# A change to a kernel

A Trainium2 kernel in Tile. Each change is traced through the code before it is run; then its result is given, and at the end why.

## The inputs

The reference program's inputs, by name, type and shape:

~~~text
x: float32 [12500, 128]
src: int32 [212500]
dst: int32 [212500]
edge_weight: float32 [212500]
L0_gnn_W1: float32 [128, 64]
L0_gnn_a_src1: float32 [64]
L0_gnn_a_dst1: float32 [64]
L0_gnn_b1: float32 [64]
L0_gnn_W2: float32 [64, 128]
L0_gnn_a_src2: float32 [128]
L0_gnn_a_dst2: float32 [128]
L0_gnn_b2: float32 [128]
L1_gnn_Wq: float32 [128, 128]
L1_gnn_bq: float32 [128]
L1_gnn_Wk: float32 [128, 128]
L1_gnn_bk: float32 [128]
L1_gnn_Wv: float32 [128, 128]
L1_gnn_bv: float32 [128]
L1_gnn_Wskip: float32 [128, 128]
L1_gnn_bskip: float32 [128]
L1_gnn_Wo: float32 [128, 128]
L1_gnn_bo: float32 [128]
L1_gnn_g1: float32 [128]
L1_gnn_b1: float32 [128]
L1_gnn_Wf1: float32 [128, 512]
L1_gnn_bf1: float32 [512]
L1_gnn_Wf2: float32 [512, 128]
L1_gnn_bf2: float32 [128]
L1_gnn_g2: float32 [128]
L1_gnn_b2: float32 [128]
L2_gnn_Wm: float32 [257, 128]
L2_gnn_bm: float32 [128]
L2_gnn_W1: float32 [256, 128]
L2_gnn_b1: float32 [128]
L2_gnn_W2: float32 [128, 128]
L2_gnn_b2: float32 [128]
~~~

## The kernel

This version passes the check below. Parts that the changes do not touch are left out, as marked.

~~~python
from contextlib import ExitStack
import concourse.bass as bass
import concourse.tile as tile
from concourse import mybir
from concourse.bass import ds
from concourse.masks import make_identity
from concourse._compat import with_exitstack
F32 = mybir.dt.float32
I32 = mybir.dt.int32
BF16 = mybir.dt.bfloat16
F8 = mybir.dt.float8e4
AF = mybir.ActivationFunctionType
# ... lines 13 to 17 left out
E = 212500
P = 128
T = (N + P - 1) // P
# ... lines 21 to 30 left out
NG = (U + GS - 1) // GS
# ... lines 32 to 42 left out
EP = max((U * (T - 1) + U + WF) * P + 1, CP * P)
GT = 7
XW = D + H
# ... lines 46 to 51 left out
def gnn_kernel(ctx, tc, a, out):
# ... lines 53 to 108 left out
    def psum(shape, tag, name):
        pool, banks = ps_now
        return pool.tile(shape, F32, tag=tag, name=name, bufs=banks[tag])
# ... lines 112 to 169 left out
    with tc.tile_pool(name="edges", bufs=1) as ep:
# ... lines 171 to 191 left out
        tail = lambda t: t[E:EP, :].rearrange("(p f) o -> p (f o)", p=1)
        SY.dma_start(tail(src_e), pad)
        SY.dma_start(tail(ew_e), pad)
# ... lines 195 to 198 left out
        SY.dma_start(tail(dst_e), pad2)
# ... lines 200 to 203 left out
        pf = psum([P, P], "mm", "pf")
# ... lines 205 to 208 left out
    with tc.If(r_unsorted > 0):
        sort_edges(tc, a, dram, psum, ident, None, src_e, ew_e, dst_e)
# ... lines 211 to 254 left out
    def chunks(out, x, on):
        o = out.rearrange("p (r b) -> p r b", b=RC)
        for b0 in range(0, RC, 4):
            n = min(4, RC - b0)
            px = psum([P, 4, P], "b", "px")
# ... lines 260 to 283 left out
    def prepared(wp):
# ... lines 285 to 296 left out
        before = dst_e[RC * P - 1:RC * P, :]
# ... lines 298 to 342 left out
        p2 = psum([P, P], "mm", "p2")
# ... lines 344 to 352 left out
        at = wp.tile([1, T], F32, name="at")
        V.scalar_tensor_tensor(at, flag, -float(2 * T), ord_, op0=ALU.mult, op1=ALU.add)
        V.tensor_scalar_add(at, at, float(2 * T - 1))
        yield
        pfl = psum([P, P], "mm", "pfl")
        PE.matmul(pfl[:, :T], ones[0:1, :], flag, start=True, stop=True)
        p3 = psum([P, P], "mm", "p3")
        PE.transpose(p3[:T, 0:1], at, ident[0:1, 0:1])
# ... lines 361 to 393 left out
    def before_gat1(dp, t0, x):
        at = slice(t0, t0 + GT)
        st = dp.tile([P, GT, V.BN_STATS_DIM], F32, name="st")
# ... lines 397 to 403 left out
        rs = RS[:, at]
# ... lines 405 to 407 left out
        V.scalar_tensor_tensor(NM[:, at], mv[:, :, 0], -1.0, rs, op0=ALU.mult, op1=ALU.mult)
        yield
        pm = psum([P, 512], "h", "pm")[:, :GT * (HID + 2)].rearrange("p (t c) -> p t c", t=GT)
        for j0, n in ((0, 4), (4, GT - 4)):
# ... lines 412 to 417 left out
            pt = psum([P, 4, P], "t", "pt")
# ... lines 419 to 430 left out
        V.tensor_copy(AM[:, at, :], pm[:, :, HID:])
        yield
        V.tensor_copy(r[:, :, HID + 1:], AM[:, at, 0:1])
# ... lines 434 to 448 left out
        gens, live, more, turn = iter(gens), [], True, 0
# ... lines 450 to 459 left out
    with tc.manual_schedule(), tc.tile_pool(name="prepared", bufs=1) as wp, \
            tc.tile_pool(name="before", bufs=3) as dp:
# ... lines 462 to 465 left out
        with tc.tile_pool(name="fold", bufs=1) as fp:
            for wx, rows_, cols, n in ((w1x, P, HID, "1"), (w2x, HID, D, "2")):
                pt = psum([P, P], "mm", "pt")
# ... lines 469 to 471 left out
                pv = psum([P, P], "mm", "pv")
                PE.matmul(pv[:rows_, :2], wt, avs[n], start=True, stop=True)
                V.tensor_copy(wx[:, cols:cols + 2], pv[:rows_, :2])
            pt = psum([P, P], "mm", "pt")
# ... lines 476 to 478 left out
            pv = psum([P, P], "mm", "pv")
            PE.matmul(pv, wt, wo, start=True, stop=True)
            V.tensor_add(wres, pv, ident)
            pv = psum([P, P], "mm", "pv")
# ... lines 483 to 490 left out
    with tc.tile_pool(name="prep", bufs=1) as pp:
        n_over = nc.values_load(NOV[0:1, 0:1], min_val=0, max_val=T)
        with tc.For_i(0, n_over) as i:
# ... lines 494 to 503 left out
            r0 = lower(pp, first, tg, P, "pa")
# ... lines 505 to 508 left out
            V.tensor_sub(dg, r1, r0)
            V.tensor_copy(ROWG[:, ds(t, 1)], r0)
            V.tensor_copy(DEGG[:, ds(t, 1)], dg)
            pt = psum([P, P], "mm", "pt")
# ... lines 513 to 520 left out
    def w_(shape, name, bufs=None):
        return work.tile(shape, F32, name=name, bufs=bufs)
    def norm(src, rs, nm):
        st = w_([P, V.BN_STATS_DIM], "st")
# ... lines 525 to 550 left out
    def transposed(src, cols=D):
        pt = psum([P, 512], "mm", "pt")
# ... lines 553 to 569 left out
    def gat_begin(t, hT, wx, c, table):
        pm = psum([P, 512], "mm", "pm")
# ... lines 572 to 604 left out
    def after_gat2(t, r, x):
# ... lines 606 to 612 left out
        pm = psum([P, 512], "mm", "pm")
# ... lines 614 to 632 left out
    def after_attn(t, r, x):
# ... lines 634 to 642 left out
        pt = psum([P, 512], "mm", "pt")
# ... lines 644 to 649 left out
        po = psum([P, 512], "mm", "po")[:, :D]
# ... lines 651 to 659 left out
        pt = psum([P, 512], "mm", "pt")
# ... lines 661 to 665 left out
        pf = psum([P, FF // P, P], "mm", "pf")
# ... lines 667 to 673 left out
        p2 = psum([P, 512], "mm", "p2")[:, :D]
# ... lines 675 to 688 left out
        pm = psum([P, 512], "mm", "pm")
# ... lines 690 to 694 left out
    def after_max(t, r, x):
        yield
        hT = yield from transposed(act_norm(t, x))
        pm = psum([P, 512], "mm", "pm")
# ... lines 699 to 708 left out
        ph = psum([P, 512], "mm", "ph")
# ... lines 710 to 715 left out
        pu = psum([P, 512], "mm", "pu")
# ... lines 717 to 740 left out
    def listed(table, c, begin, chunk, wid, ew=False, dt=F32):
        with tc.tile_pool(name="loop", bufs=1) as lp, tc.tile_pool(name="edge", bufs=1) as ed:
            acc = lp.tile([P, XW], F32, name="l_acc")
# ... lines 744 to 749 left out
            at = lp.tile([P, 1], F32, name="l_at")
# ... lines 751 to 753 left out
            st = {"acc": acc, "m": m, "s": s, "ad": adt, "q": qt, "q3": q3, "h": hr, "deg": deg, "ed": ed,
                  "res": res}
            n_over = nc.values_load(NOV[0:1, 0:1], min_val=0, max_val=T)
            with tc.For_i(0, n_over) as i:
# ... lines 758 to 760 left out
                V.tensor_copy(at, ROWG[:, ds(t, 1)])
                V.tensor_copy(deg, DEGG[:, ds(t, 1)])
                V.tensor_copy(rem, deg)
                with tc.For_i(0, n):
                    pos = lp.tile([P, K], F32, name="l_pos")
                    V.tensor_scalar(pos, jslot, at, float(E - 1), op0=ALU.add, op1=ALU.min)
# ... lines 767 to 790 left out
                    V.tensor_scalar_add(at, at, float(K))
# ... lines 792 to 794 left out
    def gat_listed(table, c):
        def begin(t, st):
            h, m, s, acc, ad, res = (st[k] for k in ("h", "m", "s", "acc", "ad", "res"))
            SY.dma_start(h[:, :c + 2], table[ds(t * P, P), :])
            V.tensor_copy(ad, AD[:, ds(t, 1)])
            V.tensor_copy(acc[:, :c], h[:, :c])
            V.memset(s[:, 0:1], 1.0)
            V.tensor_copy(m[:, 0:1], MX[:, ds(t, 1)])
            def end():
                V.tensor_copy(res[:, :c], acc[:, :c])
                V.tensor_copy(res[:, c:c + 1], s[:, 0:1])
            return end
        def chunk(g, mk, ng, st):
            m, s, acc, ad, ed = (st["m"][:, 0:1], st["s"][:, 0:1], st["acc"][:, :c], st["ad"],
# ... lines 809 to 819 left out
            ex = ed.tile([P, K], F32, name="ex")
# ... lines 821 to 830 left out
            V.scalar_tensor_tensor(acc, acc, corr, red[:, :c], op0=ALU.mult, op1=ALU.add)
        listed(table, c + 2, begin, chunk, c + 1)
    def attn_listed():
        def begin(t, st):
            SY.dma_start(st["q3"], tq[ds(t * P, P), :])
            joined(st["q"], st["q3"], D)
            V.memset(st["acc"], 0.0)
            V.memset(st["m"], -BIG)
            def end():
                V.tensor_copy(st["res"], st["acc"])
            return end
        def chunk(g, mk, ng, st):
            m, acc, q, ed = st["m"], st["acc"], st["q"], st["ed"]
# ... lines 844 to 863 left out
            a3 = acc.rearrange("p (h d) -> p h d", h=H)
            V.tensor_mul(a3, a3, corr.unsqueeze(2).to_broadcast([P, H, HV]))
            V.tensor_add(acc, acc, red)
        listed(tkv, D + XW, begin, chunk, XW)
    def plain_listed(table, c, init, ew, chunk):
        def begin(t, st):
            V.memset(st["acc"], init)
            def end():
                V.tensor_copy(st["res"][:, :D], st["acc"][:, :D])
# ... lines 873 to 876 left out
        listed(table, c, begin, whole, D + 1, ew=ew)
    def max_chunk(g, mk, ng, st):
        acc, ew, ed = st["acc"][:, :D], st["ew"], st["ed"]
        for j in range(K):
            V.scalar_tensor_tensor(g[:, j, :], st["ww"], ew[:, j:j + 1], g[:, j, :],
                                   op0=ALU.mult, op1=ALU.add)
        V.tensor_add(g, g, ng.unsqueeze(2).to_broadcast([P, K, D]))
        red = ed.tile([P, D], F32, name="red")
        V.reduce_max(red, over_slots(g), AX.X)
        V.tensor_max(acc, acc, red)
    def sum_chunk(g, mk, ng, st):
        acc, ed = st["acc"][:, :D], st["ed"]
        V.tensor_mul(g, g, mk.unsqueeze(2).to_broadcast([P, K, D]))
        red = ed.tile([P, D], F32, name="red")
        V.reduce_sum(red, over_slots(g), AX.X)
        V.tensor_add(acc, acc, red)
    def chunks_of(u):
        return min(U, CH - u * U)
    def groups_of(u):
        n = chunks_of(u)
        return [(c, min(GS, n - c)) for c in range(0, n, GS)]
    def by4(tag, name):
        return psum([P, 512], tag, name).rearrange("p (j e) -> p j e", e=P)
    def one_hot(out, pm):
        S.activation(out, pm[:, :out.shape[1], :], AF.Relu, scale=-1.0, bias=ones[:, 0:1],
                     saturate=False)
    def per_node(f, c, n):
        pm = by4("pm", "pm_st")
        PE.matmul(pm[:, :n, :].rearrange("p j e -> p (j e)"), NF, f[:, c * P:(c + n) * P],
                  start=True, stop=True)
        return pm
    def per_edge(f, c, n):
        pm = by4("pm", "pm_se")
        for j in range(n):
            PE.matmul(pm[:, j, :], f[:, (c + j) * P:(c + j + 1) * P], NF, start=True, stop=True)
        return pm
    RG = 4
    RU = RG * NG
    def last_rows(pool):
        tn_i = pool.tile([T, 1], I32, name="tn_i", bufs=1)
        V.tensor_scalar(tn_i, nid_i[:T, 0:1], -P, None, op0=ALU.mult)
        tn1 = pool.tile([T, 1], F32, name="tn1", bufs=1)
        V.tensor_copy(tn1, tn_i)
        yield
        n = 4 * P
        o1 = pool.tile([T, n], BF16, name="lo1", bufs=1)
        V.memset(o1, 1.0)
        for c0 in range(0, EW, n):
            n = min(n, EW - c0)
            rd_ = pool.tile([T, 4 * P + 1], F32, name="lrd")
            k = max(0, WB * P - c0)
            if k:
                V.memset(rd_[0:1, :k], -1.0)
            if k < n + 1:
                e0 = c0 + k - WB * P
                SY.dma_start(rd_[0:1, k:n + 1],
                             dst_e[e0:e0 + n + 1 - k, :].rearrange("(p f) o -> p (f o)", p=1))
            at1 = dst_e[(U - WB) * P + c0:(U - WB) * P + c0 + 1, :]
            SY.dma_start(rd_[1:, :n + 1],
                         bass.AP(at1.tensor, at1.offset, [[U * P, T - 1], [1, n + 1]]))
            for i in range(4):
                yield
            lst = pool.tile([T, 4 * P], F32, name="lst")[:, :n]
            V.tensor_tensor(lst, rd_[:, 1:n + 1], rd_[:, :n], ALU.not_equal)
            yield
            dl = pool.tile([T, 4 * P], F32, name="ldl")[:, :n]
            V.tensor_scalar(dl, rd_[:, :n], tn1, FAR, op0=ALU.add, op1=ALU.min)
            yield
            V.tensor_scalar(dl, dl, -1.0, -FAR, op0=ALU.max, op1=ALU.add)
            yield
            V.tensor_tensor(dl, dl, lst, ALU.mult)
            yield
            V.tensor_scalar_add(dl, dl, FAR)
            yield
            xb = pool.tile([T, 4 * P], BF16, name="lxb")[:, :n]
            S.copy(xb, dl)
            hi, lo = yield from square(pool, dl, [T, n], f"lq{n}")
            for k, y in enumerate((o1[:, :n], o1[:, :n], xb, hi, lo)):
                SY.dma_start(last_d[:, k, c0:c0 + n], y)
            yield
# ... lines 957 to 968 stand in the diff
            yield
        def x_load(self, t):
            if self.source is not None:
                self.x[t] = features(self.source, t, self.width)
            yield
        def gather(self, u, i):
            c, n = groups_of(u)[i]
            g = self.pool.tile([P, GS, self.wid], self.dt, name="g", bufs=self.bufs)
            for j in range(n):
                k = u * U + c + j
                GP.indirect_dma_start(
                    out=g[:, j, :], out_offset=None, in_=self.table,
                    in_offset=bass.IndirectOffsetOnAxis(ap=IDX[:, k:k + 1], axis=0))
            self.gs[u, i] = g
            yield
        def one_hots(self, u, name):
            return self.pool.tile([P, VW, P], F8, name=name)
        def node_hots(self, u):
            st = self.one_hots(u, "st")
            SY.dma_start(st.rearrange("p w n -> p (w n)"), st_d[u])
            return st
        def tile_load(self, t):
            if self.made:
                se = self.se[t] = self.one_hots(t, "se")
                SY.dma_start(se.rearrange("p w n -> p (w n)"), se_d[t])
            else:
                f = self.fa[t] = self.pool.tile([5, EW], BF16, name="fa")
                SY.dma_start(f, self.feats[t])
            yield
        def batches(self, t):
            ws = [w for w in range(VW) if 0 <= t * U + w - WB < CH]
            return [ws[i:i + 4] for i in range(0, len(ws), 4)]
# ... lines 1001 to 1008 stand in the diff
            elif b == 0:
                self.se[t] = self.one_hots(t, "se")
                if t in (0, T - 1):
                    V.memset(self.se[t], 0.0)
            if not self.made:
                pm = per_edge(self.fa[t], ws[0], len(ws))
            yield
            if not self.whole:
                se = self.se[t][:, at, :]
            if self.made:
                S.copy(se, self.se[t][:, at, :])
            else:
                one_hot(se, pm)
            if not self.whole and b == n - 1:
                SY.dma_start(se_d[t], self.se[t].rearrange("p w n -> p (w n)"))
            yield
            for j, w in enumerate(ws):
                x, i = self.rhs[t * U + w - WB]
                m = x.shape[2]
                PE.matmul(acc[:, :m], se[:, j, :], x[:, i, :], start=(b == 0 and j == 0),
# ... lines 1029 to 1035 stand in the diff
            r = yield from self.result(t, acc)
            yield
            yield from post(t, r, self.x.pop(t, None))
        def listed_too(self, t, r):
            w = self.wids
            V.copy_predicated(r[:, :w], FLAG[:, t:t + 1].to_broadcast([P, w]), self.gt[:, :w])
        def summed(self, acc, w):
            r = self.pool.tile([P, XW], F32, name="r")
            if self.whole:
                S.copy(r[:, :w], acc[:, :w])
                yield
            else:
                r3 = self.pool.tile([P, 2, XW], F32, name="r3")
                S.copy(r3[:, :, :w], acc[:, w:3 * w].rearrange("p (i c) -> p i c", i=2))
                yield
                V.tensor_add(r[:, :w], acc[:, :w], r3[:, 0, :w])
                V.tensor_add(r[:, :w], r[:, :w], r3[:, 1, :w])
            return r
    def edge_pass(name, table, wid, dt, wids, work_of, post, extra=()):
        nonlocal ps_now
        w = work_of
        with tc.tile_pool(name=name, bufs=2) as pool, \
                tc.tile_pool(name="ps_" + name, bufs=1, space=PSUM) as pp, tc.manual_schedule():
            ps_now, w.pool, w.table, w.wid, w.dt, w.wids = (pp, w.banks), pool, table, wid, dt, wids
            cal = {}
            def at(r, rank, g):
                cal.setdefault(r, []).append((rank, g))
# ... lines 1063 to 1079 stand in the diff
                at(rt + RU - 4, 1, w.ends(u, post))
            for g in extra:
                at(0, 1, g(pool))
            live, r = [], min(cal)
            while live or cal:
                live += cal.pop(r, [])
                live.sort(key=lambda g: g[0])
                live = [g for g in live if next(g[1], live) is not live]
                r += 1
    def nodes_of(pool, u):
        f = pool.tile([5, EW], BF16, name="fe", bufs=2)
        SY.dma_start(f[:, :U * P], feat_d[u, :, WB * P:(WB + U) * P])
        if u > 0:
            SY.dma_start(f[:, U * P:(U + WF) * P], feat_d[u - 1, :, (WB + U) * P:])
        if u + 1 < T:
            SY.dma_start(f[:, (U + WF) * P:], feat_d[u + 1, :, :WB * P])
        return f
    def spread(u, f, sts, c, n, each):
        todo = [(u, c, c, n)]
        if u > 0 and c < WF:
            todo.append((u - 1, c, U + c, min(n, WF - c)))
        lo = max(c, U - WB)
        if u + 1 < T and lo < c + n:
            todo.append((u + 1, lo, U + WF + lo - (U - WB), c + n - lo))
        pm = {}
        lag = 0 if f is None else 2
        for i in range(len(todo) + lag):
            if i >= lag:
                t, c0, at, m = todo[i - lag]
                for j in range(m):
                    each(c0 + j, t, sts[:, at + j, :], i == lag and j == 0,
                         i == len(todo) + lag - 1 and j == m - 1)
            if lag and 1 <= i <= len(todo):
                _, _, at, m = todo[i - 1]
                one_hot(sts[:, at:at + m, :], pm[i - 1])
            if lag and i < len(todo):
                pm[i] = per_node(f, todo[i][2], todo[i][3])
            if lag or i == len(todo) - 1:
                yield
    def edges_of(pool, u, k, h):
        g = -(-U // k)
        n = pool.tile([g * h, (k + 2) * P + 1], BF16, name="n0")
        d = first_d[0, u * U * P:u * U * P + 1]
        SY.dma_start(n, bass.AP(d.tensor, d.offset,
                                [[k * P, g], [0, h], [1, (k + 2) * P + 1]]))
        return n
    def logits(pool, k, h, u):
        g = -(-U // k)
        lg = pool.tile([P, k, g + 2, h], F32, name="lg", bufs=4)
        n = chunks_of(u)
        if n < U:
            V.memset(lg, 0.0)
        else:
            for c in range(U, g * k + 1):
                V.memset(lg[:, c % k, 1 + c // k, :], 0.0)
        if u == 0:
            V.memset(lg[:, k - 1, 0, :], 0.0)
        return lg
    def neighbours(lgs, u, k):
        lg = lgs[u]
        if u > 0:
            S.copy(lg[:, k - 1, 0, :], lgs[u - 1][:, (U - 1) % k, 1 + (U - 1) // k, :])
        if u + 1 < T:
            S.copy(lg[:, U % k, 1 + U // k, :], lgs[u + 1][:, 0, 1, :])
    def node_max(pool, lg, n0, k, h, pb):
        g = -(-U // k)
        r, w = g * h, (k + 2) * P
        fw = pool.tile([r, w], F32, name="fw")
        todo = None
        def forward():
            s0, n, lt = todo
            V.tensor_tensor_scan(fw[:, s0 * P:(s0 + n) * P], n0[:, s0 * P:(s0 + n) * P],
                                 lt[:r, :n, :].rearrange("p j e -> p (j e)"),
                                 fw[:, s0 * P - 1:s0 * P] if s0 else 0.0,
                                 op0=ALU.add, op1=ALU.max)
        for s0 in range(0, k + 2, 4):
            n = min(4, k + 2 - s0)
            if todo:
                forward()
            lt = by4("pm", "lt")
            for s in range(s0, s0 + n):
                g0 = (s - 1) // k + 1
                PE.transpose(lt[:r, s - s0, :],
                             lg[:, (s - 1) % k, g0:g0 + g, :].rearrange("p g h -> p (g h)"), ident)
            todo = s0, n, lt
            yield
        forward()
        yield
        bw = pool.tile([r, w - P], F32, name="bw")
        V.tensor_tensor_scan(bw[:, ::-1], n0[:, P + 1:w + 1][:, ::-1], fw[:, P:][:, ::-1], 0.0,
                             op0=ALU.add, op1=ALU.max)
        yield
        pb = pb[:, :k * r].rearrange("p (s r) -> p s r", s=k)
        for s in range(k):
            PE.transpose(pb[:, s, :], bw[:, s * P:(s + 1) * P], ident[:r, :r])
        yield
        return pb.rearrange("p s (g h) -> p s g h", g=g)
    def split_in_place(out, x, w):
        a, b, c = (out[..., i * w:(i + 1) * w] for i in range(3))
        S.copy(a, x)
        yield
        V.tensor_tensor(x, x, a, ALU.subtract)
        S.copy(b, x)
        yield
        V.tensor_tensor(c, x, b, ALU.subtract)
    class gat(Pass):
        chain_at, e2_at, tile_at = RU + 5, range(RU + 13, 2 * RU + 1, 2), 2 * RU
        def __init__(self, c, source=None):
# ... lines 1188 to 1193 stand in the diff
        def load(self, u):
            if self.made:
                self.f[u] = None
                self.st[u] = self.node_hots(u)
            else:
                self.f[u] = nodes_of(self.pool, u)
            yield
        def load2(self, u):
            self.n0[u] = edges_of(self.pool, u, 1, 1)
            yield
        def e1(self, u, i):
            pool, c = self.pool, self.c
            if i == 0:
                self.lg[u] = logits(pool, 1, 1, u)
                self.ex = psum([P, 512], "ex", "ex")
                if not self.made:
                    self.st[u] = self.one_hots(u, "st")
                    if u in (0, T - 1):
                        V.memset(self.st[u], 0.0)
            lg, ex = self.lg[u], self.ex
            last = chunks_of(u) - 1
            c0, n = groups_of(u)[i]
            def each(k, t, st, first, stop):
                PE.matmul(ex[:, 6 * k:6 * k + 6], st,
                          ADX[:, t, :, :].rearrange("p s v -> p (s v)"),
                          start=(first and c0 == 0), stop=(stop and c0 + n - 1 == last))
            yield from spread(u, self.f[u], self.st[u], c0, n, each)
            S.copy(lg[:, 0, 1 + c0:1 + c0 + n, :], self.gs[u, i][:, :n, c + 1:c + 2])
            if c0 + n - 1 == last:
                if not self.made:
                    SY.dma_start(st_d[u], self.st[u].rearrange("p w n -> p (w n)"))
                am = self.am[u] = pool.tile([P, U, 2], F32, name="am", bufs=3)
                n = last + 1
                V.tensor_reduce(am[:, :n, :],
                                ex[:, :6 * n].rearrange("p (c s v) -> p c v s", s=3, v=2),
                                AX.X, ALU.add)
            yield
        def chain(self, u):
            pool, c = self.pool, self.c
            n = chunks_of(u)
            am, lg = self.am[u], self.lg[u]
            neighbours(self.lg, u, 1)
            yield
            ps_ = psum([P, 512], "ex", "pbx")
            pb = yield from node_max(pool, lg, self.n0[u], 1, 1, ps_)
            ml = pool.tile([P, 2, U], F32, name="ml")
            V.tensor_tensor(ml[:, 0, :n], am[:, :n, 0], pb[:, 0, :n, 0], ALU.add)
            V.tensor_tensor(ml[:, 1, :n], am[:, :n, 0], lg[:, 0, 1:1 + n, 0], ALU.add)
            V.scalar_tensor_tensor(ml[:, :, :n], ml[:, :, :n], 0.2, ml[:, :, :n],
                                   op0=ALU.mult, op1=ALU.max)
            V.tensor_max(ml[:, 0, :n], ml[:, 0, :n], am[:, :n, 1])
            d = pool.tile([P, 2, U], F32, name="d")
            V.tensor_tensor(d[:, 0, :n], ml[:, 1, :n], ml[:, 0, :n], ALU.subtract)
            V.tensor_tensor(d[:, 1, :n], am[:, :n, 1], ml[:, 0, :n], ALU.subtract)
            p = self.p[u] = ps_[:, 256:256 + 2 * U].rearrange("p (i c) -> p i c", i=2)
            S.activation(p[:, :, :n], d[:, :, :n], AF.Exp)
            yield
            lo = self.lo[u] = pool.tile([P, U, 2], F32, name="lo")
            fi = FIRST[:, u * U:u * U + n]
            V.tensor_mul(lo[:, :n, 0], p[:, 1, :n], fi)
            S.copy(lo[:, :n, 1], fi)
            yield
        def e2(self, u, i):
            pool, c, w = self.pool, self.c, self.w
            c0, m = groups_of(u)[i]
            if self.whole:
                xs = pool.tile([P, GS, w], F32, name="xf", bufs=14)
                x = xs[:, :m, :]
            else:
                x = psum([P, 512], "x", "x")[:, :m * w].rearrange("p (j c) -> p j c", c=w)
            V.tensor_mul(x[:, :, :c + 1], self.gs[u, i][:, :m, :c + 1],
                         self.p[u][:, 0, c0:c0 + m].unsqueeze(2).to_broadcast([P, m, c + 1]))
            if self.whole:
                S.copy(x[:, :, c + 1:], self.lo[u][:, c0:c0 + m, :])
            else:
                yield
                S.copy(x[:, :, c + 1:], self.lo[u][:, c0:c0 + m, :])
                xs = pool.tile([P, GS, 3 * w], BF16, name="xs", bufs=12)
                yield from split_in_place(xs[:, :m, :], x, w)
            for j in range(m):
                self.rhs[u * U + c0 + j] = xs, j
            yield
        def tile_load(self, t):
            yield from super().tile_load(t)
            hs = self.hs[t] = self.pool.tile([P, self.c + 2], F32, name="hs_", bufs=3)
            SY.dma_start(hs, self.table[rows(t), :])
            yield
        def result(self, t, acc):
            pool, c, w = self.pool, self.c, self.w
            r = yield from self.summed(acc, w)
            corr = pool.tile([P, 1], F32, name="corr")
            V.tensor_sub(corr, r[:, c + 1:c + 2], r[:, c + 2:c + 3])
            V.tensor_scalar_add(corr, corr, 1.0)
            V.scalar_tensor_tensor(r[:, :c + 1], self.hs[t][:, :c + 1], corr, r[:, :c + 1],
                                   op0=ALU.mult, op1=ALU.add)
            self.listed_too(t, r)
            return r
    class attn(Pass):
# ... lines 1292 to 1297 stand in the diff
            self.lg, self.q, self.p = {}, {}, {}
        def load(self, u):
            self.st[u] = self.node_hots(u)
            for t in (u, u + 1):
                if t < T and t not in self.q:
                    self.q[t] = self.pool.tile([P, 3 * D], BF16, name="q", bufs=5)
                    SY.dma_start(self.q[t], tq[rows(t), :])
            yield
        def load2(self, u):
            self.n0[u] = edges_of(self.pool, u, 3, H)
            yield
        def e1(self, u, i):
            pool = self.pool
            if i == 0:
                self.lg[u] = logits(pool, 3, H, u)
            lg = self.lg[u]
            c0, n = groups_of(u)[i]
            qe = []
            def each(k, t, st, first, stop):
                if first:
                    qe.append(by4("qe", "qe"))
                for s in range(3):
                    PE.matmul(qe[0][:, k - c0, :], st, self.q[t][:, s * D:(s + 1) * D],
                              start=(first and s == 0), stop=(stop and s == 2))
            yield from spread(u, None, self.st[u], c0, n, each)
            k = self.gs[u, i][:, :n, 0:D]
            V.tensor_mul(k, qe[0][:, :n, :], k)
            V.reduce_sum(lg[:, :n, 1 + i, :], k.rearrange("p k (h d) -> p k h d", h=H), AX.X)
            yield
        def chain(self, u):
            pool = self.pool
            lg = self.lg[u]
            neighbours(self.lg, u, 3)
            yield
            ps_ = psum([P, 512], "ex", "pbx")
            pb = yield from node_max(pool, lg, self.n0[u], 3, H, ps_)
            g = -(-U // 3)
            d = pool.tile([P, 3, g, H], F32, name="d")
            V.tensor_tensor(d, lg[:, :, 1:g + 1, :], pb, ALU.subtract)
            p = self.p[u] = ps_[:, 256:256 + 3 * g * H].rearrange("p (g s h) -> p g s h", s=3, h=H)
            S.activation(p, d.rearrange("p s g h -> p g s h"), AF.Exp)
            yield
        def e2(self, u, i):
            pool = self.pool
            c0, m = groups_of(u)[i]
            v = self.gs[u, i][:, :m, D:].rearrange("p k (h d) -> p k h d", h=H)
            pi = self.p[u][:, i, :m, :].unsqueeze(3).to_broadcast([P, m, H, HV])
            xs = pool.tile([P, GS, XW], F32, name="xf", bufs=14)
            V.tensor_mul(xs[:, :m, :].rearrange("p k (h d) -> p k h d", h=H), v, pi)
            for j in range(m):
                self.rhs[u * U + c0 + j] = xs, j
            yield
        def result(self, t, acc):
            r = yield from self.summed(acc, XW)
            self.listed_too(t, r)
# ... lines 1353 to 1359 stand in the diff
            self.prev, self.w, self.fm = 0.0, {}, {}
        def load(self, u):
            pool = self.pool
            e0, n = u * U * P, chunks_of(u) * P
            w = self.w[u] = pool.tile([9, U * P], BF16, name="w", bufs=3)
            for i in range(3):
                SY.dma_start(w[3 * i:3 * i + 3, :n], ewf_d[:, e0:e0 + n])
            n0 = self.n0[u] = pool.tile([P, U * P], BF16, name="n0", bufs=3)
            SY.dma_start(n0[:, :n], first_d[0, P + e0:P + e0 + n].partition_broadcast(P))
            yield
        def e1(self, u, i):
            pool = self.pool
            c0, m = groups_of(u)[i]
            cols = slice(c0 * P, (c0 + m) * P)
            g = self.gs[u, i]
            pg = psum([P, 512], "pg", "pg")[:, :m * P]
            for j in range(m):
                PE.matmul(pg[:, j * P:(j + 1) * P], g[:, j, :], ident, is_transpose=True,
                          start=(j == 0), stop=False)
            PE.matmul(pg, WW, self.w[u][:, cols], start=False, stop=True)
            yield
            fm = pool.tile([P, GS, P], F32, name="fm", bufs=4)
            V.tensor_tensor_scan(fm[:, :m, :].rearrange("p j e -> p (j e)"), self.n0[u][:, cols],
                                 pg, self.prev, op0=ALU.add, op1=ALU.max)
            self.prev = fm[:, m - 1, P - 1:P]
            yield
            pt = by4("x", "pt_f")
            for j in range(m):
                PE.transpose(pt[:, j, :], fm[:, j, :], ident)
            yield
            ft = pool.tile([P, GS, D + 1], F32, name="xf", bufs=12)
            V.memset(ft[:, :, D:], 1.0)
            S.copy(ft[:, :m, :D], pt[:, :m, :])
            for j in range(m):
                self.rhs[u * U + c0 + j] = ft, j
            yield
        def result(self, t, acc):
            r = yield from self.summed(acc, D + 1)
            self.listed_too(t, r)
# ... lines 1399 to 1405 stand in the diff
        def e1(self, u, i):
            c0, m = groups_of(u)[i]
            for j in range(m):
                self.rhs[u * U + c0 + j] = self.gs[u, i], j
            yield
    gat_listed(t1, HID)
    edge_pass("gat1", t1, HID + 2, F32, HID + 1, gat(HID), after_gat1, [last_rows])
    gat_listed(t2, D)
    edge_pass("gat2", t2, D + 2, F32, D + 1, gat(D, a["x"]), after_gat2)
    attn_listed()
    edge_pass("attn", tkv, D + XW, F32, XW, attn(), after_attn)
    with tc.tile_pool(name="wwp", bufs=1) as wp:
        ww = wp.tile([P, D], F32, name="ww")
        SY.dma_start(ww, a["L2_gnn_Wm"][2 * D, :].partition_broadcast(P))
        def with_ww(g, mk, ng, st):
            st["ww"] = ww
            max_chunk(g, mk, ng, st)
        plain_listed(ts_, D, -BIG, True, with_ww)
    edge_pass("max", ts_, D, F32, D + 1, maximum(), after_max)
    plain_listed(th, D + 1, 0.0, False, sum_chunk)
    edge_pass("sum", th, D + 1, F32, D + 1, total(), after_sum)
def sort_edges(tc, a, dram, psum, ident, tri, src_e, ew_e, dst_e):
    nc = tc.nc
    V, S, G, PE, SY = nc.vector, nc.scalar, nc.gpsimd, nc.tensor, nc.sync
    B = SP_
    cnt_d = dram.tile([NP, 1], F32, name="cnt_d")
    start_d = dram.tile([NP, 1], F32, name="start_d")
    rank_d = dram.tile([E, 1], F32, name="rank_d")
    def at(ix):
        return bass.IndirectOffsetOnAxis(ap=ix[:, 0:1], axis=0)
    def col(ap, e, n):
        return ap[ds(e, n)].rearrange("(p o) -> p o", o=1)
    with tc.tile_pool(name="sort", bufs=1) as sp:
        low = sp.tile([B, B], F32, name="low")
        V.memset(low, 1.0)
        G.affine_select(out=low, in_=low, compare_op=ALU.is_gt, fill=0.0, base=0,
                        pattern=[[-1, B]], channel_multiplier=1)
        zero = sp.tile([P, T], F32, name="zero")
        V.memset(zero, 0.0)
        SY.dma_start(cnt_d.rearrange("(p t) o -> p (t o)", p=P), zero)
        with tc.For_i(0, E, B) as e:
            dc = sp.tile([B, 1], I32, name="dc")
            SY.dma_start(dc, col(a["dst"], e, B))
            dr = sp.tile([B, B], I32, name="dr")
            SY.dma_start(dr, a["dst"][ds(e, B)].partition_broadcast(B))
            dcf = sp.tile([B, 1], F32, name="dcf")
            V.tensor_copy(dcf, dc)
            same = sp.tile([B, B], F32, name="same")
            V.tensor_scalar(same, dr, dcf, None, op0=ALU.is_equal)
            tot = sp.tile([B, 1], F32, name="tot")
            V.reduce_sum(tot, same, AX.X)
            V.tensor_mul(same, same, low)
            rk = sp.tile([B, 1], F32, name="rk")
            V.reduce_sum(rk, same, AX.X)
            c0 = sp.tile([B, 1], F32, name="c0")
            G.indirect_dma_start(out=c0, out_offset=None, in_=cnt_d, in_offset=at(dc))
            last = sp.tile([B, 1], F32, name="last")
            V.scalar_tensor_tensor(last, rk, 1.0, tot, op0=ALU.add, op1=ALU.is_lt)
            V.scalar_tensor_tensor(last, last, float(NP), dcf, op0=ALU.mult, op1=ALU.add)
            to = sp.tile([B, 1], I32, name="to")
            V.tensor_copy(to, last)
            V.tensor_add(rk, rk, c0)
            V.tensor_add(tot, tot, c0)
            SY.dma_start(rank_d[ds(e, B), :], rk)
            G.indirect_dma_start(out=cnt_d, out_offset=at(to), in_=tot, in_offset=None,
                                 bounds_check=NP - 1, oob_is_err=False)
        cnt = sp.tile([P, T], F32, name="cnt")
        SY.dma_start(cnt, cnt_d.rearrange("(p t) o -> p (t o)", p=P))
        run = sp.tile([P, T], F32, name="run")
        V.tensor_tensor_scan(run, cnt, zero, 0.0, op0=ALU.add, op1=ALU.add)
        pt = psum([P, P], "mm", "pt")
        PE.transpose(pt[:1, :], run[:, T - 1:T], ident)
        tots = sp.tile([1, P], F32, name="tots")
        V.tensor_copy(tots, pt[:1, :])
        zrow = sp.tile([1, P], F32, name="zrow")
        V.memset(zrow, 0.0)
        runs = sp.tile([1, P], F32, name="runs")
        V.tensor_tensor_scan(runs, tots, zrow, 0.0, op0=ALU.add, op1=ALU.add)
        V.tensor_sub(runs, runs, tots)
        pb = psum([P, P], "mm", "pb")
# ... lines 1486 to 1491 left out
        with tc.For_i(0, E, B) as e:
# ... lines 1493 to 1501 left out
            G.indirect_dma_start(out=s0, out_offset=None, in_=start_d, in_offset=at(dc))
# ... lines 1503 to 1508 left out
            for dst, val in ((dst_e, dcf), (src_e, scf), (ew_e, wc)):
                G.indirect_dma_start(out=dst, out_offset=at(to), in_=val, in_offset=None,
# ... lines 1511 to 1536 left out
~~~

## The check

Each version is built for the chip and then run in the instruction-level simulator with its race detector on. The run must end, and the outputs must be finite and agree with the reference within bounds. A version can fail by a data race, a semaphore race, a deadlock, NaN or inf, wrong values, a read of memory that it has not written, or a refusal by the build. The simulator fills memory that was never written with NaN and refuses most reads of bytes that still belong to an earlier tile. Tile gives a tile its slot at its first write; tiles of one tag take their slots in the order in which the code first writes them, while other ready work may be reordered; a deadlock over slots is found when the kernel is built.

## Change 1, to the kernel above

~~~diff
--- before.py
+++ after.py
@@ -957,12 +957,13 @@
     class Pass:
         feats, bufs = feat_d, 18
         chain_at, e2_at, tile_at = None, None, None
+        tail = 0, 0, 0
         banks = {}
         source, width = None, D
         made, whole = True, True
         def __init__(self):
             self.rhs, self.gs, self.f, self.fa, self.x, self.n0 = {}, {}, {}, {}, {}, {}
-            self.st, self.se = {}, {}
+            self.st, self.se, self.acc = {}, {}, {}
         def load(self, u):
             yield
         def load2(self, u):
@@ -1001,8 +1002,8 @@
         def batch(self, t, b, n):
             ws = self.batches(t)[b]
             if b == 0:
-                self.acc = psum([P, 512], "acc", "acc")
-            acc = self.acc
+                self.acc[t] = psum([P, 512], "acc", "acc")
+            acc = self.acc[t]
             at = slice(ws[0], ws[-1] + 1)
             if self.whole:
                 se = self.pool.tile([P, 4, P], F32, name="sef", bufs=3)[:, :len(ws), :]
@@ -1029,7 +1030,7 @@
                           stop=(b == n - 1 and j == len(ws) - 1))
             yield
         def ends(self, t, post):
-            acc = self.acc
+            acc = self.acc.pop(t)
             gt = self.pool.tile([P, XW], F32, name="gt")
             SY.dma_start(gt[:, :self.wids], gen_d[rows(t), :self.wids])
             self.gt = gt
@@ -1063,17 +1064,19 @@
             for u in range(T):
                 r0 = u * RU
                 at(r0 - RU, 0, w.load(u))
-                at(r0 + RU - 4, 0, w.load2(u))
+                at(r0 + RU - 4 - w.tail[0] * (u == T - 1), 0, w.load2(u))
                 for i, _ in enumerate(groups_of(u)):
                     at(r0 - RU + i * RG, 0, w.gather(u, i))
                     at(r0 + i * RG, 5, w.e1(u, i))
                     if w.e2_at is not None:
-                        at(r0 + w.e2_at[i], 4, w.e2(u, i))
+                        at(r0 + w.e2_at[i] - w.tail[0] * (u == T - 1), 4, w.e2(u, i))
                 if w.chain_at is not None:
-                    at(r0 + w.chain_at, 3, w.chain(u))
+                    at(r0 + w.chain_at - w.tail[0] * (u == T - 1), 3, w.chain(u))
                 n = len(w.batches(u))
                 rt = r0 + w.tile_at
-                at(rt - RU, 0, w.tile_load(u))
+                loads = rt - RU
+                rt -= w.tail[1] * (u == T - 2) + w.tail[2] * (u == T - 1)
+                at(min(loads, rt + RU - 9 - 3 * (n - 1) - 2), 0, w.tile_load(u))
                 at(rt, 0, w.x_load(u))
                 for b in range(n):
                     at(rt + RU - 9 - 3 * (n - 1 - b), 2, w.batch(u, b, n))
@@ -1188,6 +1191,7 @@
             super().__init__()
             self.c, self.w, self.source, self.made = c, c + 3, source, source is not None
             self.whole = self.made
+            self.tail = (0, 0, 0) if self.made else (0, 0, 0)
             self.banks = {"pm": 2, "acc": 2, "ex": 2, "mm": 2} if self.made else \
                 {"pm": 2, "x": 2, "acc": 1, "ex": 2, "mm": 1}
             self.lg, self.am, self.p, self.lo, self.hs = {}, {}, {}, {}, {}
@@ -1292,6 +1296,7 @@
         bufs, source, width = 17, x2d, 2 * D
         chain_at, tile_at = RU + 7, 2 * RU + 2
         e2_at = [RU + 15 + r for r in (0, 2, 4, 6, 7, 11)]
+        tail = 17, 11, 31
         banks = {"pm": 1, "acc": 2, "ex": 1, "qe": 2, "mm": 2}
         def __init__(self):
             super().__init__()
@@ -1353,7 +1358,7 @@
             return r
     class maximum(Pass):
         feats, bufs, source, made = last_d, 20, xd, False
-        tile_at = 12
+        tile_at, tail = 12, (0, 0, 0)
         banks = {"pm": 1, "x": 2, "acc": 1, "pg": 2, "mm": 2}
         def __init__(self):
             super().__init__()
@@ -1399,7 +1404,7 @@
             return r
     class total(maximum):
         bufs, made = 24, True
-        tile_at = 10
+        tile_at, tail = 10, (0, 0, 0)
         banks = {"acc": 2, "mm": 2}
         def load(self, u):
             yield
~~~

### Trace

1. Hunks in order.
 - `Pass`: adds `tail = 0, 0, 0` and makes `self.acc` a dict.
 - `batch`: the PSUM tile of tag "acc" goes into `self.acc[t]`.
 - `ends`: takes it with `self.acc.pop(t)`.
 - `edge_pass`: for u = T-1, `load2`, `e2` and `chain` start `tail[0]` rounds earlier. `rt` drops by `tail[1]` for T-2 and `tail[2]` for T-1. `tile_load` starts at the smaller of two rounds.
 - `gat`: `tail` is zeros in both arms.
 - `attn`: `tail = 17, 11, 31`, with banks `{"pm": 1, "acc": 2, "ex": 1, "qe": 2, "mm": 2}`.
 - `maximum` and `total`: zeros.

2. Constants. `RU = RG * NG` with RG = 4. The list `e2_at` of attn has six entries, indexed by group, so NG is at most 6. gat's `range(RU + 13, 2 * RU + 1, 2)` holds enough entries only when NG is at least 6. Hence NG = 6 and RU = 24. In attn, `lg[:, :n, 1 + i, :]` with k = 3 fixes GS = 3, so U lies in 16 to 18. U and N stand in left-out lines. If U is 17 and T is 98, the 1661 chunks of E = 212500 leave the last tile 1661 - 97*17 = 12 chunks, in 4 groups, and T-2 is full with 6 groups.

3. The accumulator dict. Does every `ends` find its key? `batch(t, 0, n)` writes `self.acc[t]`, and `ends` runs at rt+20, after the last batch at rt+15, whose matmuls fall about two rounds later. The shift of `rt` moves both together. The key is present, and with two tiles' batches interleaved each tile now keeps its own bank. The dict closes well.

4. Zero tails. For gat, maximum, total and all ordinary u, `rt` is unchanged, and `min(loads, rt + RU - 9 - 3 * (n - 1) - 2)` is `min(rt - 24, rt + 13 - 3 * (n - 1))`. The first is smaller for any n up to 13. Nothing moves in those passes.

5. attn, last tile; let r0 be its base round. New rounds:
 - `load2` at r0+3.
 - `e1(i)` at r0, +4, +8, +12.
 - `chain` at r0+24+7-17 = r0+14.
 - `e2` at r0+22, +24, +26, +28.
 
 Does the chain find complete logits? `spread` with f None has lag 0 and yields once; the next round does `V.reduce_sum(lg[...])`. So e1(3) writes lg at r0+13, before r0+14. `n0` is loaded at r0+3 and read from r0+16. `neighbours` copies from `lgs[T-2]`, whose last e1 ended at r0-3. The inputs are ready, with one round to spare.

6. Same for T-2, whose `chain` is not moved: it starts at (r0-24)+31 = r0+7 and reads `lgs[u + 1][:, 0, 1, :]`, written by e1(T-1, 0) at r0+1. That holds too.

7. Now the "ex" tag, which has one bank in attn. `ps_ = psum([P, 512], "ex", "pbx")` holds `pb` and also the exponentials: `p = self.p[u] = ps_[:, 256:...]`. The readers of p are the `V.tensor_mul(xs[...], v, pi)` of `e2(u, i)`. So the tile lives from the `pb` transposes until the last e2 of that u. Does the previous tile's bank come free before the next chain's first write?

8. Rounds of a chain starting at s:
 - s: neighbours.
 - s+1: first `lt` transposes.
 - s+2: forward and second `lt` (the loop `range(0, 5, 4)` has two trips).
 - s+3: last forward.
 - s+4: `bw`.
 - s+5: `PE.transpose(pb[:, s, :], ...)`, the first write to the "ex" tile.
 - s+6: `V.tensor_tensor(d, ...)` reads pb, then `S.activation(p, ..., AF.Exp)`.

9. Ordinary trips, u to u+1: chain u+1 starts at 24+31 = 55 in u's rounds and first writes "ex" at 60. The e2 of u start at 39, 41, 43, 45, 46 and 50. All six precede round 60, so one bank is enough. The same holds for the first trips and for T-3 to T-2.

10. The last trip: chain T-1 starts at r0+14 and first writes "ex" at r0+19, with pb read and p written at r0+20. The e2 of T-2 are not moved, because the subtraction carries `(u == T - 1)`. They start at r0-24+{39, 41, 43, 45, 46, 50} = r0+{15, 17, 19, 21, 22, 26}. At the least those at r0+21, r0+22 and r0+26 still read p of T-2 after the code has issued the new tile's first write. Within r0+19 chain has rank 3 and e2 rank 4, so that one follows the write as well.

11. Does some order let it through? The pb transposes of T-1 need the only "ex" slot, which is released after every accessor of T-2's tile, including `e2(T-2, 5)`. Under `tc.manual_schedule()` the VectorE stream keeps the written order: `V.tensor_tensor(d, ...)` of r0+20 waits for those transposes, and the `tensor_mul` that would free the bank stands behind it. The Trainium skill's PSUM page says the VectorE queue is strict FIFO, so the later multiply cannot overtake. That is a cycle.

12. If the scheduler could move ready work, would the cycle open? `xs` has tag "xf", and tiles of one tag are first written in code order. e2(T-1, 0) at r0+22 (rank 4) and e2(T-1, 1) at r0+24 write their "xf" tiles before e2(T-2, 5) at r0+26. e2(T-1, 0) reads p of T-1, which needs the bank; the bank needs e2(T-2, 5); and that one's "xf" tile comes after e2(T-1, 0)'s. So the cycle closes by tag order as well. Fourteen "xf" slots do not help, since the order is what binds.

13. Is T-2 surely a six-group tile? `chunks_of` returns `min(U, CH - u * U)`, and a last tile with any chunk makes T-2 full, so at least 16 chunks give six groups. The unseen value of U does not matter.

14. The rest, briefly. T-2: rt = r0+26-11 = r0+15, last batch at r0+30, ends at r0+35. T-1: rt = r0+19, last batch at r0+34, ends at r0+39. The last e2 starts at r0+28, so the right-hand sides come early enough. `self.gt` of T-2 is used at r0+36, before T-1 replaces it at r0+39. How far the two `after_attn` chains crowd the "mm" banks lies in left-out lines. No second fault is established.

15. Weighing: the dict and the batch timings hold. The chain of T-1, pulled 17 rounds forward, asks for the single "ex" bank while T-2's exponentials in it still have readers later in the code. The wait is circular on every permitted order and concerns slots, so it should be met while the kernel is built, before any value is computed. Forecast: deadlock.

Verdict before the run: it deadlocks (chance of passing: 5 in 100).

### Result

The version deadlocked.

~~~text
DeadlockException: Deadlock detected!
Tile pbx_84061 (needed by I-84108, InstMatmult from kernel.py::1177) is waiting for a slot of tag 'ex' of pool 'ps_attn' (bufs=1); all of that tag's slots are held by pbx_83972.
If the tiles on a line above must be live at the same time, raise bufs= for their tag or give some of them another tag.
  line 1538, in kernel: with tile.TileContext(nc) as tc:
~~~

## Trying a fix

Steps 7 to 11 found it: `pbx_84061` is the last tile's `pb` and exponentials, `pbx_83972` the tile before's, in the one slot of 'ex'. A second bank would make nine; 'qe' falls idle after the last `e1`, so it can serve the moved chain.

~~~diff
--- before.py
+++ after.py
@@ -1335,5 +1335,5 @@
             neighbours(self.lg, u, 3)
             yield
-            ps_ = psum([P, 512], "ex", "pbx")
+            ps_ = psum([P, 512], "qe" if u == T - 1 else "ex", "pbx")
             pb = yield from node_max(pool, lg, self.n0[u], 3, H, ps_)
             g = -(-U // 3)
~~~

The last chain no longer waits for the exponentials of T-2. With four groups, the last `e1` reads its 'qe' tile at r0+13, six rounds before the new first write, and both tags keep their bank counts, eight in all. No later 'qe' tile follows in this pass. The remaining risk is a hidden second fault: the two `after_attn` chains, now four rounds apart, share two 'mm' banks and buffers in left-out lines. A pass is likely. Chance of passing: 83 in 100.

The patched version passed the check.

The run confirms the cause and that the pass completes on the shared tag; the patched version was not run on a chip. The patch cures the fault: code order no longer demands an occupied slot, and no shift is given up. "With four groups" rests on left-out lines; a sixth `e1` would use 'qe' after r0+19. A `tail[0]` of 9 or less, with `tail[1]` and `tail[2]` adjusted, would put the new first write after T-2's last `e2` in code order; that was not run.

## Why change 1 failed

A slot is free only after its tile's last reader, and the first write of the tile that takes the slot next may not be needed by work that this reader must follow. Tiles of one tag are first written in code order, a stated rule of the builder; here "xf" supplies that order. Before the change the next tile's `pb` transposes came at round 60, after the last `e2` at 50.

On a chip. The build stops while the instructions are being ordered, so no program exists and nothing reaches a chip.

The trace in hindsight. The forecast was right. Steps 8 to 10 and 12 decided it, and they hold.

Step 2's U = 17 and T = 98 are suppositions over left-out lines; the cycle needs only a full T-2 with six groups and a non-empty last tile. Step 11's statement that `tc.manual_schedule()` keeps the written VectorE order is a guess at the builder, and step 12 makes it unnecessary. The first message left the "mm" doubt of step 14 open; the patched version, with the same `tail` and two "mm" banks, passed, so no second fault showed there. The trace named none.

To carry over. When a change starts one tile's stage earlier, recount for each tag it writes whether the last reader of the tile whose slot is needed still comes first in code order, including readers of a second value kept in the same bank. Where it does not, see whether that reader must follow work that needs the new write; if so, the wait is circular.
